# A change to a kernel

A Trainium2 kernel in raw Bass. Each change is traced through the code before it is run; then its result is given, and at the end why.

## The inputs

From the reference program:

~~~python
kernel_name = 'mk_xattn_ffn_d2_seqx_r8_8733a9'
~~~

The reference program's inputs, by name, type and shape:

~~~text
x: float32 [8, 128, 128]
ctx_1024: float32 [8, 128, 128]
L0_xattn_wqg: float32 [128]
L0_xattn_bqg: float32 [128]
L0_xattn_wkg: float32 [128]
L0_xattn_bkg: float32 [128]
L0_xattn_wvg: float32 [128]
L0_xattn_bvg: float32 [128]
L0_xattn_wql: float32 [128]
L0_xattn_bql: float32 [128]
L0_xattn_wkl: float32 [128]
L0_xattn_bkl: float32 [128]
L0_xattn_wvl: float32 [128]
L0_xattn_bvl: float32 [128]
L0_xattn_wp: float32 [128]
L0_xattn_bp: float32 [128]
L0_ffn_sim_matrix: float32 [128, 16]
L0_ffn_gates: float32 [16]
L0_ffn_q_proj: float32 [16, 128, 64]
L0_ffn_k_proj: float32 [16, 128, 64]
L0_ffn_v_proj: float32 [16, 128, 64]
L0_ffn_o_proj: float32 [16, 64, 128]
L1_xattn_Wk: float32 [128, 128]
L1_xattn_bk: float32 [128]
L1_xattn_Wq: float32 [128, 128]
L1_xattn_bq: float32 [128]
L1_xattn_Wc: float32 [128, 128]
L1_xattn_bc: float32 [128]
L1_ffn_Wg: float32 [128, 8]
L1_ffn_W1: float32 [8, 128, 176]
L1_ffn_W2: float32 [8, 128, 176]
L1_ffn_W3: float32 [8, 176, 128]
L1_ffn_Ws1: float32 [128, 352]
L1_ffn_Ws2: float32 [128, 352]
L1_ffn_Ws3: float32 [352, 128]
~~~

## The kernel

This version passes the check below. Parts that the changes do not touch are left out, as marked.

~~~python
import math
from contextlib import ExitStack
import concourse.bass as bass
from concourse import mybir
F32 = mybir.dt.float32
F32R = mybir.dt.float32r
BF16 = mybir.dt.bfloat16
I32 = mybir.dt.int32
U32 = mybir.dt.uint32
ALU = mybir.AluOpType
ACT = mybir.ActivationFunctionType
AX = mybir.AxisListType
NB = 8
T = 128
C = 128
H0, D0 = 4, 32
E0, HD = 16, 64
H1, D1 = 16, 8
E1, HID = 8, 176
HS = 2 * HID
HALF = NB // 2
EPS = 1e-5
NEG = -1e30
RUP = HS + E1 * HID
NSHARED = HS // 128
NROUTED = E1 * HID // 128
NCH = NSHARED + NROUTED + 1
S0_SCALE = C ** -0.5
A_SCALE = HD ** -0.5
S1_SCALE = D1 ** -0.5
Q3 = 4 * NB + 3
NU = 2 * NB
F4 = Q3 + 20
# ... lines 34 to 39 stand in the diff
    a = ap.unsqueeze(axis)
    shape = list(a.shape)
    shape[axis] = n
    return a.to_broadcast(shape)
def build(nc, x_d, ctx_d, ctxT_d, cols_d, rows_d, kv_d, wattn_d, wqkv_d, wo_d, wa_d, wb_d, wdn_d, wg_d, out_d):
    starts, ends = {}, {}
    with ExitStack() as ctx:
        def sb(name, shape, dt=F32):
            t = ctx.enter_context(nc.sbuf_tensor(name, shape, dt))
            ends[name] = nc.sbuf_base
            starts[name] = nc.sbuf_base - math.prod(shape[1:]) * mybir.dt.size(dt)
            return t
        def over(name, shape, dt, under, skip=0):
            at = starts[under] + skip
            assert at + math.prod(shape[1:]) * mybir.dt.size(dt) <= ends[under]
            return nc.alloc_sbuf_tensor_at(name, shape, dt, offset=at)
        def sem(name):
            return ctx.enter_context(nc.semaphore(name))
# ... lines 58 to 71 left out
        wdn = sb("wdn", [128, NCH, C])
        wg = sb("wg", [C, E1])
        ident = sb("ident", [128, 128])
# ... lines 75 to 81 left out
        part8 = sb("part8", [128, E1])
# ... lines 83 to 86 left out
        selw = sb("selw", [128, E1, HID], BF16)
# ... lines 88 to 99 left out
        cm = sb("cm", [C, 2, 2 * HALF])
        cs = sb("cs", [C, 2, 2 * HALF])
        sim2 = sb("sim2", [C, E0])
        simn = sb("simn", [C, E0])
        sgate = sb("sgate", [128, E0])
        lg = sb("lg", [T, NB, E0])
        ga = sb("ga", [T, NB, E0])
        f1 = sb("f1", [T, NB, E0])
        f2 = sb("f2", [T, NB, E0])
        gv = sb("gv", [T, 6, NB])
        best = sb("best", [T, HALF, 8])
        where = sb("where", [T, HALF, 8], U32)
        wheref = sb("wheref", [T, HALF, 2])
        gin = sb("gin", [T, NB, E0])
        gex = sb("gex", [T, NB, E0])
# ... lines 115 to 122 stand in the diff
        qkT = sb("qkT", [HD, 2, 2, T])
        s2 = sb("s2", [T, 2, T])
        mx2 = sb("mx2", [T, NB])
        nmx2 = sb("nmx2", [T, NB])
        den2 = sb("den2", [T, NB])
        rden2 = sb("rden2", [T, NB])
        pn = sb("pn", [T, 2, T])
        pT2 = sb("pT2", [T, 2, T])
        aT = sb("aT", [2 * HD, 2, T])
        m16 = sb("m16", [128, E0])
        mixT = sb("mixT", [2 * HD, E0 // 2, T])
        qf = sb("qf", [T, C])
        qsp = sb("qsp", [T, 16, 4, D1])
        ks = sb("ks", [128, NB, 4, T], F32R)
        qs = sb("qs", [128, NB, 4, T], F32R)
        xn3T = sb("xn3T", [C, T])
        vm = sb("vm", [T, 2, H1, 32])
        ksp = sb("ksp", [T, NB * H1, 4, D1])
        exT = sb("exT", [T, 2, 4, 4 * T])
        negm = sb("negm", [T, 2, 4, 4])
        msp = sb("msp", [T, 4, 32])
        mT = sb("mT", [128, 2, T], F32R)
        ysb = sb("ysb", [128, 4, T])
        ry = sb("ry", [T, H1])
        yq = sb("yq", [T, H1, D1])
        yT = sb("yT", [C, 2, T])
        vT = exT[:, 0, :, :].rearrange("p a n -> p (a n)").rearrange("p (v n) -> p v n", v=2)
        bd = exT[:, 1, :, :].rearrange("p a n -> p (a n)").rearrange("p (f v i n) -> p f v i n", f=2, v=2, i=HALF)
        early = mixT[:, :, :].rearrange("p r t -> p (r t)")
        sc = early[:, 0:512].rearrange("p (f v i e) -> p f v i e", f=2, v=2, i=HALF)
# ... lines 153 to 158 stand in the diff
        walo = over("walo", [C, RUP], F32R, "wa")
        wblo = over("wblo", [C, RUP], F32R, "wb")
        wdlo = over("wdlo", [128, NCH, C], F32R, "wdn")
        wahi = over("wahi", [C, RUP], F32R, "ksp")
        wbhi = over("wbhi", [C, RUP], F32R, "ksp", 4 * RUP)
        wdhi = sb("wdhi", [128, NCH, C], F32R)
        hparts = qs[:, :, :, :].rearrange("p b g t -> p (b g t)").rearrange("p (k n) -> p k n", n=4 * T)
        hhi, hlo = hparts[:, 0:3, :], hparts[:, 3:6, :]
        psum = ctx.enter_context(nc.psum_tensor("psum", [128, 8, 512], F32))
        PB = [psum[:, i, :] for i in (0, 4, 1, 5, 2, 6, 7, 3)]
        score_pair, turned_pair = psum[:, 0:2, :], psum[:, 2:4, :]
        ld_x = [sem(f"ld_x{i}") for i in range(2)]
        ld_ctx = [sem(f"ld_ctx{i}") for i in range(2)]
        ld_vec = sem("ld_vec")
# ... lines 173 to 195 left out
        rb_ready = sem("rb_ready"); hm_ready = sem("hm_ready"); qkv_done = sem("qkv_done")
# ... lines 197 to 199 left out
        mix_ready = sem("mix_ready"); o_ready = sem("o_ready")
        kp_ready = sem("kp_ready"); ksp_ready = sem("ksp_ready"); ksT_ps = sem("ksT_ps"); ks_ready = sem("ks_ready")
        xn3_ready = sem("xn3_ready"); xn3T_ps = sem("xn3T_ps"); xn3T_ready = sem("xn3T_ready")
        qp_ready = sem("qp_ready"); qsp_ready = sem("qsp_ready"); qsT_ps = sem("qsT_ps"); qs_ready = sem("qs_ready")
        vm_ready = sem("vm_ready")
        s3_ready = sem("s3_ready"); mx3_ready = sem("mx3_ready"); msp_ready = sem("msp_ready")
        mT_ps = sem("mT_ps"); mT_ready = sem("mT_ready"); sT_ready = sem("sT_ready"); ex_ready = sem("ex_ready")
        pv_done = sem("pv_done"); y_ready = sem("y_ready"); z_ps = sem("z_ps"); z_used = sem("z_used"); yT_ps = sem("yT_ps")
        yT_ready = sem("yT_ready"); c_ready = sem("c_ready"); x3_stats = sem("x3_stats")
        xn4_ready = sem("xn4_ready"); xn4T_ps = sem("xn4T_ps"); xn4T_ready = sem("xn4T_ready")
        rt_ps = sem("rt_ps"); rt_used = sem("rt_used"); rin_ready = sem("rin_ready"); rex_ready = sem("rex_ready")
        wparts_ready = sem("wparts_ready"); wT_ps = sem("wT_ps"); wT_ready = sem("wT_ready")
        up_ready = sem("up_ready"); gated_ready = sem("gated_ready"); prod_ready = sem("prod_ready")
        hid_ready = sem("hid_ready"); hhi_ready = sem("hhi_ready"); hlo_ready = sem("hlo_ready")
# ... lines 214 to 219 stand in the diff
            return slice(D0 * h, D0 * h + D0)
        def chunk_rows(ch):
            return min(128, RUP - 128 * ch)
        def is_routed(k):
# ... lines 224 to 229 stand in the diff
            return Q3 + 2 * (HALF * hf + HALF - 1) + 10
        def quarter(j):
            return slice(32 * j, 32 * j + 32)
        def score_bank(j):
            return 2 * (j % 2)
        def turned_score_bank(j):
            return 4 + 3 * (j % 2)
        def key_bank(hf):
            return 0 if hf else 5
        def turned_key_bank(b):
            return (6, 7, 7, 3, 7, 3, 7, 3)[b]
        def keys_of(hf):
            return slice(HALF * H1 * hf, HALF * H1 * hf + HALF * H1)
        def query_bank(b):
            return 7 if b < HALF else 6
# ... lines 245 to 251 stand in the diff
            else:
                eng.wait_ge(hid_ready, k + 1)
        block = ctx.enter_context(nc.Block())
        @block.sync
        def _(sp):
            sp.dma_start(xr[:, bs(0), :], x_d[:, bs(0), :]).then_inc(ld_x[0], 16)
            sp.dma_start(cx[:, bs(0), :], ctx_d[:, bs(0), :]).then_inc(ld_ctx[0], 16)
            sp.dma_start(xr[:, bs(1), :], x_d[:, bs(1), :]).then_inc(ld_x[1], 16)
            sp.dma_start(cx[:, bs(1), :], ctx_d[:, bs(1), :]).then_inc(ld_ctx[1], 16)
            sp.dma_start(rowv[:, :], rows_d.partition_broadcast(128)).then_inc(ld_vec, 16)
            sp.dma_start(cxT[:, :], ctxT_d).then_inc(ld_ctxT, 16)
            sp.dma_start(wattn[:, :, :], wattn_d).then_inc(ld_attn, 16)
            sp.dma_start(wqkv[:, :, :], wqkv_d).then_inc(ld_qkv, 16)
            sp.dma_start(wo[:, :, :], wo_d).then_inc(ld_o, 16)
            sp.dma_start(wa[:, :], wa_d).then_inc(ld_up, 16)
            sp.dma_start(wb[:, :], wb_d).then_inc(ld_up, 16)
            sp.dma_start(wg[:, :], wg_d).then_inc(ld_up, 16)
# ... lines 269 to 277 stand in the diff
            steps = [0]
            def link(ins):
                steps[0] += 1
                ins.then_inc(pool_step, 1)
                pool.wait_ge(pool_step, steps[0])
            link(nc.gpsimd.memset(ident[:, :], 0.0))
            nc.gpsimd.affine_select(out=ident[:, :], in_=ident[:, :], compare_op=ALU.not_equal, fill=1.0, base=0,
                                    pattern=[[-1, 128]], channel_multiplier=1).then_inc(c_id, 1)
            nc.gpsimd.memset(m16[:, :], -0.5).then_inc(c_pool, 1)
            nc.gpsimd.iota(orderi[:, :], [[1, E0]], base=0, channel_multiplier=0).then_inc(c_pool, 1)
            def power(dst, src, signal):
                nc.gpsimd.tensor_tensor(dst, src, m16[:, 0:src.shape[1]], ALU.pow).then_inc(signal, 1)
            def rstd_of(n, k, b0, b1):
                pool.wait_ge(ve_ready, n)
                power(rstd[:, k, b0:b1], ve[:, k, b0:b1], rstd_ready)
# ... lines 293 to 297 left out
            link(nc.gpsimd.memset(causal[:, :], 0.0))
# ... lines 299 to 306 left out
            nc.gpsimd.memset(wparts[:, :, :], 0.0).then_inc(zeroed, 1)
            nc.gpsimd.memset(msp[:, :, :], 0.0).then_inc(zeroed, 1)
            link(nc.gpsimd.memset(vm[:, :, :, :], 0.0))
            link(nc.gpsimd.memset(vm[:, :, :, D1:D1 + 1], 1.0))
# ... lines 311 to 321 left out
            def split_weights(ch):
                n = chunk_rows(ch)
                c = slice(128 * ch, 128 * ch + n)
                pool.wait_ge(whi_ready, ch + 1)
                low_part(walo[:, c], wa[:, c], wahi[:, c])
                low_part(wblo[:, c], wb[:, c], wbhi[:, c])
                low_part(wdlo[0:n, ch, :], wdn[0:n, ch, :], wdhi[0:n, ch, :]).then_inc(wlo_ready, 1)
            for b in range(NB):
# ... lines 330 to 333 left out
                if b < NCH // 2:
# ... lines 335 to 340 left out
            def split_hidden(k):
                n = chunk_rows(k % NCH)
# ... lines 343 to 345 left out
                low_part(hlo[0:n, k % 3, :], hid[0:n, k % 2, :], hhi[0:n, k % 3, :]).then_inc(hlo_ready, 1)
            for s in range(Q3, LAST):
# ... lines 348 to 352 left out
                for hf in range(2):
                    if s == tail(hf):
# ... lines 355 to 358 left out
        def _(act):
            act.dma_start(colsim[:, :], cols_d).then_inc(ld_vec, 16)
            for h in range(H0):
                act.dma_start(kv[head_rows(h), :, :].rearrange("p v e -> p (v e)"), kv_d[h, :].partition_broadcast(D0)).then_inc(ld_vec, 16)
# ... lines 363 to 371 left out
            def take_xn2T(hf):
                act.wait_ge(xn2T_ps, hf + 1)
                nc.scalar.activation(xn2T[:, bs(hf), :].rearrange("p b t -> p (b t)"), PB[6 + hf][:, :], ACT.Copy).then_inc(xn2T_ready, 1)
# ... lines 375 to 377 left out
            def take_rwT(hf):
                act.wait_ge(rwT_ps, hf + 1)
                nc.scalar.activation(rwT[:, bs(hf), :].rearrange("p b t -> p (b t)"), PB[7 if hf else 2][:, 0:256].bitcast(BF16), ACT.Copy).then_inc(rwT_ready, 1)
            def high_keys(hf):
                act.wait_ge(kp_ready, hf + 1)
                nc.scalar.activation(ksp[:, keys_of(hf), 0:4:2, :].bitcast(F32R), bc(PB[key_bank(hf)][:, :].rearrange("p (h d) -> p h d", d=D1), 2, 2),
                                     ACT.Copy).then_inc(khi_ready, 1)
            def repeat_low_keys(hf):
                act.wait_ge(klo_ready, hf + 1)
                nc.scalar.activation(ksp[:, keys_of(hf), 3, :], ksp[:, keys_of(hf), 1, :], ACT.Copy).then_inc(ksp_ready, 1)
            def take_ks(b):
                act.wait_ge(ksT_ps, b + 1)
                nc.scalar.activation(ks[:, b, :, :].rearrange("p g t -> p (g t)"), PB[turned_key_bank(b)][:, :], ACT.Copy).then_inc(ks_ready, 1)
# ... lines 391 to 396 left out
            nc.scalar.activation(identb[:, :], ident[:, :], ACT.Copy)
            nc.scalar.activation(sel[:, :, :], bc(part16[:, :], 2, 128), ACT.Copy).then_inc(c_sel, 1)
# ... lines 399 to 408 left out
            def wide_marks():
                nc.scalar.activation(sel2[:, :, :, :].rearrange("p r j d -> p (r j) d"), bc(part16[:, :], 2, HD), ACT.Copy)
                nc.scalar.activation(selw[:, :, :], bc(part8[:, :], 2, HID), ACT.Copy).then_inc(c_sel, 1)
                nc.scalar.activation(sel4[:, :, :], bc(part4[:, :], 2, 128), ACT.Copy).then_inc(c_sel, 1)
            def take_qkv(b):
                act.wait_ge(qkv_done, 4 * b + 4)
# ... lines 415 to 417 left out
                nc.scalar.activation(qk[:, b % 2, :], bank[:, 0:2 * HD], ACT.Copy)
                nc.scalar.activation(v2[:, b % 2, :, :], bc(bank[:, 2 * HD:3 * HD], 1, 2), ACT.Copy).then_inc(qk_ready, 1)
            def take_qkT(b):
# ... lines 421 to 423 left out
                nc.scalar.activation(qkT[:, b % 2, :, :].rearrange("p a t -> p (a t)"), PB[1][0:HD, 0:2 * T], ACT.Copy).then_inc(qkT_ready, 1)
# ... lines 425 to 431 left out
            def take_pT(b):
# ... lines 433 to 435 left out
                nc.scalar.activation(pT2[:, b % 2, :], PB[3][:, 0:T], ACT.Copy).then_inc(pT2_ready, 1)
            def take_aT(b):
# ... lines 438 to 440 left out
                nc.scalar.activation(aT[:, b % 2, :], PB[3][:, 0:T], ACT.Copy).then_inc(aT_ready, 1)
            def take_xn3T(b):
# ... lines 443 to 445 left out
                nc.scalar.activation(xn3T[:, :], PB[query_bank(b)][:, 0:T], ACT.Copy).then_inc(xn3T_ready, 1)
            def take_qs(b):
                act.wait_ge(qsT_ps, b + 1)
                nc.scalar.activation(qs[:, b, :, :].rearrange("p g t -> p (g t)"), PB[query_bank(b)][:, :], ACT.Copy).then_inc(qs_ready, 1)
# ... lines 450 to 455 left out
            def take_mT(b):
# ... lines 457 to 459 left out
                nc.scalar.activation(mT[:, b % 2, :], PB[1][:, 0:T], ACT.Copy).then_inc(mT_ready, 1)
            def take_y(b):
# ... lines 462 to 464 left out
                nc.scalar.activation(ysb[:, :, :].rearrange("p g t -> p (g t)"), PB[3][:, :], ACT.Copy).then_inc(y_ready, 1)
            def take_yT(b):
# ... lines 467 to 469 left out
                nc.scalar.activation(yT[:, b % 2, :], PB[1][:, T:2 * T], ACT.Copy).then_inc(yT_ready, 1)
            def take_x3(b):
                act.wait_ge(x3_stats, b + 1)
                nc.scalar.activation(xr[:, b, :], PB[5][:, 0:C], ACT.Copy).then_inc(x3_ready, 1)
            def take_xn4T(hf):
                act.wait_ge(xn4T_ps, hf + 1)
                nc.scalar.activation(xn4T[:, 512 * hf:512 * hf + 512], PB[router_bank(hf)][:, :], ACT.Copy).then_inc(xn4T_ready, 1)
                act.wait_ge(xn4T_ready, hf + 1)
                nc.scalar.activation(x4hi[:, 512 * hf:512 * hf + 512], xn4T[:, 512 * hf:512 * hf + 512], ACT.Copy).then_inc(x4hi_ready, 1)
            def high_weights(ch):
                n = chunk_rows(ch)
                c = slice(128 * ch, 128 * ch + n)
                if ch == 0:
                    act.wait_ge(ld_up, 48)
                    act.wait_ge(ld_dn, 32)
                    act.wait_ge(ksT_ps, NB)
                nc.scalar.activation(wahi[:, c], wa[:, c], ACT.Copy)
                nc.scalar.activation(wbhi[:, c], wb[:, c], ACT.Copy)
                nc.scalar.activation(wdhi[0:n, ch, :], wdn[0:n, ch, :], ACT.Copy).then_inc(whi_ready, 1)
            def high_hidden(k):
                n = chunk_rows(k % NCH)
                act.wait_ge(hid_ready, k + 1)
                if k >= 3:
                    act.wait_ge(down_done, k - 2)
                nc.scalar.activation(hhi[0:n, k % 3, :], hid[0:n, k % 2, :], ACT.Copy).then_inc(hhi_ready, 1)
            def router_exp(hf):
# ... lines 496 to 503 stand in the diff
                    b_read(act, k - 2)
                n = chunk_rows(k % NCH)
                nc.scalar.activation(gated[0:n, k % 2, :], PB[0 if k % 2 == 0 else 2][0:n, :], ACT.Silu).then_inc(gated_ready, 1)
            def result(hf):
                act.wait_ge(down_done, NCH * (hf + 1))
                nc.scalar.activation(outT[:, hf, :], PB[5 if hf else 6][:, :], ACT.Copy).then_inc(out_ready, 1)
            for s in range(LAST):
                if s - F4 in (NCH + 3, 2 * NCH + 3):
                    result(0 if s - F4 == NCH + 3 else 1)
                if s < 2:
                    take_ks(6 + s)
                if s == 2:
                    wide_marks()
                if s == 5:
# ... lines 518 to 548 left out
                for hf in range(2):
                    if s == tail(hf):
                        take_xn4T(hf)
                    if s == tail(hf) + 2:
# ... lines 553 to 555 left out
                if 0 <= s - W4 < NCH:
                    high_weights(s - W4)
                if 0 <= s - F4 < 2 * NCH:
                    silu(s - F4)
                if 0 <= s - F4 - 1 < 2 * NCH:
                    high_hidden(s - F4 - 1)
        @block.vector
        def _(dve):
            steps = [0]
            def link(ins):
                steps[0] += 1
                ins.then_inc(dve_step, 1)
                dve.wait_ge(dve_step, steps[0])
            V = nc.vector
            def stats(k, b0, b1):
                for b in range(b0, b1):
                    ins = V.bn_stats(st[:, k, b, :], xr[:, b, :])
                link(ins)
                spread_of(k, b0, b1)
            def spread_of(k, b0, b1):
                for b in range(b0, b1):
                    ins = V.bn_aggr(mv[:, k, b, :], st[:, k, b, :])
                link(ins)
                V.tensor_scalar(ve[:, k, b0:b1], mv[:, k, b0:b1, 1], EPS, None, ALU.add).then_inc(ve_ready, 1)
            def normalise(dst, k, b0, b1, n, signal):
                dve.wait_ge(rstd_ready, n)
                for b in range(b0, b1):
                    ins = V.tensor_scalar(dst[:, b, :], xr[:, b, :], mv[:, k, b, 0:1], rstd[:, k, b:b + 1],
                                          ALU.subtract, ALU.mult)
                ins.then_inc(signal, 1)
            def eight_best(e):
                for i in range(HALF):
                    ins = V.max(best[:, i, :], lg[:, i, 0:e])
                link(ins)
            def places(e):
                for i in range(HALF):
                    ins = V.max_index(where[:, i, :], best[:, i, :], lg[:, i, 0:e])
                link(ins)
                link(V.tensor_copy(wheref[:, :, :], where[:, :, 0:2]))
            def two_best(e):
                a, b = f1[:, 0:HALF, 0:e], f2[:, 0:HALF, 0:e]
                V.tensor_tensor(a, bc(wheref[:, :, 0], 2, e), bc(order[:, 0:e], 1, HALF), ALU.is_equal)
                link(V.tensor_tensor(b, bc(wheref[:, :, 1], 2, e), bc(order[:, 0:e], 1, HALF), ALU.is_equal))
                link(V.tensor_tensor(a, a, b, ALU.add))
            def weigh(e, n, mask):
                p = rw[:, 0:n, 0:e]
# ... lines 602 to 608 stand in the diff
                    part = into[:, b0:b0 + n, j * e:j * e + e]
                    ins = V.tensor_copy(part, p)
                    if j < 2:
                        link(ins)
                        link(V.tensor_tensor(p, p, part, ALU.subtract))
                return ins
            def prepare():
                dve.wait_ge(ld_vec, 16 * 6)
                dve.wait_ge(c_ones, 1)
                V.tensor_scalar(wp2[:, :], cols[:, WP:WP + 1], 2.0, None, ALU.mult)
                V.tensor_scalar(rows[:, R_BQ, :], rows[:, R_BQ, :], S1_SCALE, None, ALU.mult)
                V.tensor_scalar(kb[:, 0, :], kv[:, 1, :], float(T), None, ALU.mult)
                V.tensor_scalar(kb[:, 1, :], kv[:, 3, :], float(T), None, ALU.mult)
                V.tensor_tensor(sim2[:, :], sim, sim, ALU.mult).then_inc(sim2_ready, 1)
            def marks():
                dve.wait_ge(c_id, 1)
                V.tensor_reduce(part16[:, :], ident[:, 0:3 * E0].rearrange("p (m e) -> p e m", m=3), AX.X, ALU.add)
                V.tensor_reduce(part8[:, :], ident[:, 0:3 * E1].rearrange("p (m e) -> p e m", m=3), AX.X, ALU.add)
                V.tensor_reduce(part4[:, :], ident[:, :].rearrange("p (j a g) -> p g j a", j=4, a=8)[:, :, :, 0:2], AX.XY, ALU.add).then_inc(c_part, 1)
# ... lines 628 to 630 left out
            def gate_levels():
                dve.wait_ge(egate_ready, 1)
                link(V.tensor_scalar(sgate[:, :], sgate[:, :], 1.0, None, ALU.add))
                V.reciprocal(sgate[:, :], sgate[:, :])
            def key_terms(hf):
                dve.wait_ge(k1_ready, hf + 1)
                for v in range(2):
                    ins = V.tensor_tensor(kw[:, hf, v, :, :], PB[1 + 2 * hf][:, 0:HALF * D0].rearrange("p (b e) -> p b e", e=D0),
                                          bc(kv[:, 2 * v, :], 1, HALF), ALU.mult)
                ins.then_inc(k1_used, 1)
                dve.wait_ge(k1_used, hf + 1)
                for v in range(2):
                    ins = V.tensor_tensor(kw[:, hf, v, :, :], kw[:, hf, v, :, :], bc(kb[:, v, :], 1, HALF), ALU.add)
                link(ins)
                for v, q in enumerate((BQG, BQL)):
                    V.tensor_scalar(kw[:, hf, v, :, :], kw[:, hf, v, :, :], cols[:, q:q + 1], None, ALU.mult)
            def channel_scores(hf, step):
                w = sc[:, hf, :, :, :].rearrange("p v i e -> p (v i) e")
                if step == 0:
# ... lines 650 to 653 left out
                    for v in range(2):
                        V.tensor_tensor(sc[:, hf, v, :, :], qk_sum, bc(kv[:, 2 * v, :], 1, HALF), ALU.mult)
                    for v in range(2):
                        ins = V.tensor_tensor(sc2[:, hf, v, :, :], bc(q_sum, 2, D0), bc(kv[:, 2 * v + 1, :], 1, HALF), ALU.mult)
                    ins.then_inc(s_used, 1)
                if step == 1:
                    dve.wait_ge(s_used, hf + 1)
                    link(V.tensor_tensor(sc[:, hf, :, :, :], sc[:, hf, :, :, :], sc2[:, hf, :, :, :], ALU.add))
                    for v, q in enumerate((WQG, WQL)):
                        ins = V.scalar_tensor_tensor(out=sc[:, hf, v, :, :], in0=sc[:, hf, v, :, :], scalar=cols[:, q:q + 1],
                                                     in1=kw[:, hf, v, :, :], op0=ALU.mult, op1=ALU.add)
                    link(ins)
                if step == 2:
                    link(V.tensor_reduce(cm[:, hf, :], w, AX.X, ALU.max))
                    V.tensor_tensor(w, w, bc(cm[:, hf, :], 2, D0), ALU.subtract).then_inc(sc_ready, 1)
# ... lines 669 to 672 left out
            def channel_softmax(hf):
# ... lines 674 to 677 left out
                link(V.tensor_reduce(cs[:, hf, :], e, AX.X, ALU.add))
                link(V.reciprocal(cs[:, hf, :], cs[:, hf, :]))
                link(V.scalar_tensor_tensor(out=w, in0=e, scalar=wp2[:, 0:1], in1=bc(cs[:, hf, :], 2, D0), op0=ALU.mult, op1=ALU.mult))
# ... lines 681 to 692 left out
            def norms(hf):
                n = hn[:, bs(hf)]
                link(V.tensor_tensor(n, rstd[:, 1, bs(hf)], rstd[:, 1, bs(hf)], ALU.mult))
                link(V.scalar_tensor_tensor(out=n, in0=n, scalar=float(C), in1=mv[:, 1, bs(hf), 1], op0=ALU.mult, op1=ALU.mult))
                V.tensor_scalar(n, n, 1e-24, None, ALU.max).then_inc(hn_ready, 1)
            def gate(hf, step):
                l, g0, mark = lg[:, 0:HALF, :], best[:, :, 0], f1[:, 0:HALF, :]
                if step == 0:
                    dve.wait_ge(lg_ps, hf + 1)
                    dve.wait_ge(rhn_ready, hf + 1)
                    V.tensor_tensor(l, PB[5 if hf else 1][:, 0:HALF * E0].rearrange("p (b e) -> p b e", e=E0),
                                    bc(rhn[:, bs(hf)], 2, E0), ALU.mult).then_inc(lg_used, 1)
                    dve.wait_ge(lg_used, hf + 1)
                    link(V.tensor_tensor(l, l, bc(sgate[:, :], 1, HALF), ALU.subtract))
                    eight_best(E0)
                    link(V.tensor_scalar(gv[:, 5, 0:HALF], g0, 0.0, None, ALU.max))
                    V.scalar_tensor_tensor(out=gin[:, 0:HALF, :], in0=l, scalar=0.0, in1=bc(gv[:, 5, 0:HALF], 2, E0),
                                           op0=ALU.max, op1=ALU.subtract).then_inc(gin_ready, 1)
                if step == 1:
                    places(E0)
                if step == 2:
                    two_best(E0)
                if step == 3:
                    link(V.scalar_tensor_tensor(out=mark, in0=bc(g0, 2, E0), scalar=0.0, in1=mark, op0=ALU.is_le, op1=ALU.mult))
# ... lines 717 to 723 stand in the diff
            V.memset(ones[:, :], 1.0).then_inc(c_ones, 1)
            dve.wait_ge(ld_x[0], 16)
            stats(0, 0, HALF)
            dve.wait_ge(c_pool, 2)
            V.tensor_copy(order[:, :], orderi[:, :])
            marks()
            normalise(xna, 0, 0, HALF, 1, xn1_ready)
            dve.wait_ge(ld_x[1], 16)
            stats(0, HALF, NB)
            prepare()
            key_terms(0)
            sim_norm()
            for step in range(3):
                channel_scores(0, step)
# ... lines 738 to 748 left out
            V.tensor_tensor(simn[:, :], sim, sim2[:, :], ALU.mult).then_inc(simn_ready, 1)
# ... lines 750 to 752 left out
            for step in range(6):
                gate(0, step)
            def scale_hidden(i):
                b, q = i // 4, i % 4
                dve.wait_ge(rb_ready, i + 1)
                if i >= 8:
                    dve.wait_ge(qkv_done, i - 7)
                V.tensor_tensor(hm[:, b % 2, 4 * q:4 * q + 4, :], bc(xn2T[:, b, :], 1, 4),
                                PB[4 if i % 2 == 0 else 6][:, :].rearrange("p (e t) -> p e t", e=4), ALU.mult).then_inc(hm_ready, 1)
            def split(src, dst, hi, lo):
                s4 = bc(src[:, :].rearrange("p (h d) -> p h d", d=D1), 2, 2)
                link(V.tensor_copy(dst[:, :, hi, :].bitcast(F32R), s4))
                return V.tensor_tensor(dst[:, :, lo, :], s4, dst[:, :, hi, :], ALU.subtract)
            def split_q(b):
# ... lines 767 to 769 left out
                link(V.scalar_tensor_tensor(out=qf[:, :], in0=PB[query_bank(b)][:, 0:C], scalar=S1_SCALE, in1=rows[:, R_BQ, :],
                                            op0=ALU.mult, op1=ALU.add))
                split(qf, qsp, slice(0, 2), slice(2, 4)).then_inc(qsp_ready, 1)
            def softmax2_max(b):
# ... lines 774 to 777 left out
                V.tensor_scalar(nmx2[:, b:b + 1], mx2[:, b:b + 1], -A_SCALE, None, ALU.mult).then_inc(nmx_ready, 1)
            def softmax2_norm(b):
                dve.wait_ge(p2_ready, b + 1)
                link(V.reciprocal(rden2[:, b:b + 1], den2[:, b:b + 1]))
                V.tensor_scalar(pn[:, b % 2, :], pn[:, b % 2, :], rden2[:, b:b + 1], None, ALU.mult).then_inc(pn_ready, 1)
            def mix(b, i):
# ... lines 784 to 787 left out
                V.tensor_tensor(mixT[:, 4 * i:4 * i + 4, :], bc(aT[:, b % 2, :], 1, 4),
                                PB[5][:, :].rearrange("p (r t) -> p r t", r=4), ALU.mult).then_inc(mix_ready, 1)
# ... lines 790 to 801 left out
            def split_m(b):
# ... lines 803 to 807 left out
                link(V.tensor_copy(msp[:, :, 0:4].bitcast(F32R), negm[:, b % 2, :, :]))
                V.tensor_tensor(msp[:, :, 4:8], negm[:, b % 2, :, :], msp[:, :, 0:4], ALU.subtract).then_inc(msp_ready, 1)
            def divide(b):
                dve.wait_ge(z_ps, b + 1)
                bank = PB[3][:, :].rearrange("p (h c) -> p h c", c=32)
                link(V.reciprocal(ry[:, :], bank[:, :, D1]))
                if b >= 1:
                    dve.wait_ge(yT_ps, b)
                V.tensor_tensor(yq[:, :, :], bank[:, :, 0:D1], bc(ry[:, :], 2, D1), ALU.mult).then_inc(z_used, 1)
            def after_attention(b):
                dve.wait_ge(c_ready, b + 1)
                V.bn_stats(st[:, 3, b, :], PB[5][:, 0:C]).then_inc(x3_stats, 1)
                dve.wait_ge(x3_stats, b + 1)
                spread_of(3, b, b + 1)
            def route(hf, step):
                if step == 0:
                    dve.wait_ge(rt_ps, hf + 1)
                    V.tensor_copy(lg[:, 0:HALF, 0:E1], PB[router_bank(hf)][:, 0:HALF * E1].rearrange("p (b e) -> p b e", e=E1)).then_inc(rt_used, 1)
                    dve.wait_ge(rt_used, hf + 1)
                    eight_best(E1)
                    V.tensor_tensor(gin[:, 0:HALF, 0:E1], lg[:, 0:HALF, 0:E1], bc(best[:, :, 0], 2, E1), ALU.subtract).then_inc(rin_ready, 1)
                if step == 1:
                    places(E1)
                if step == 2:
                    two_best(E1)
# ... lines 833 to 842 stand in the diff
                bank = PB[7 if k % 2 == 0 else 1][0:n, :]
                dve.wait_ge(gated_ready, k + 1)
                if k >= 2:
                    dve.wait_ge(hlo_ready, k - 1)
                if not is_routed(k):
                    V.tensor_tensor(hid[0:n, k % 2, :], gated[0:n, k % 2, :], bank, ALU.mult).then_inc(hid_ready, 1)
# ... lines 849 to 855 stand in the diff
                dve.wait_ge(down_done, k - 2)
                dve.wait_ge(hlo_ready, k)
                V.tensor_tensor(hlo[0:n, k % 3, :], hid[0:n, k % 2, :], hhi[0:n, k % 3, :].bitcast(F32), ALU.subtract).then_inc(hlo_ready, 1)
            scale_hidden(0)
            scale_hidden(1)
            dve.wait_ge(c_pool, 3)
            for s in range(LAST):
                for b in reversed(range(NB)):
                    if s == 4 * b + 7:
                        softmax2_max(b)
                    if s == 4 * b + 8:
                        softmax2_norm(b)
                    if s == 4 * b + 11:
                        mix(b, 0)
                    if s == 4 * b + 12:
# ... lines 871 to 901 left out
                for hf in range(2):
                    if 0 <= s - tail(hf) - 1 < 3:
                        route(hf, s - tail(hf) - 1)
                    if 0 <= s - tail(hf) - 4 < 2:
                        route_weights(hf, s - tail(hf) - 4)
                if 0 <= s - F4 < 2 * NCH:
                    hidden(s - F4)
                if ON_POOL <= s - F4 - 1 < 2 * NCH:
                    low_hidden(s - F4 - 1)
        @block.tensor
        def _(pe):
            mm = nc.tensor.matmul
            tr = nc.tensor.transpose
# ... lines 915 to 932 left out
            def add_rows(bank, r):
                pe.wait_ge(ld_vec, 16 * 6)
                pe.wait_ge(c_id, 1)
                mm(bank[:, :], ident[:, :], bc(rows[:, r, :], 1, HALF), start=True, stop=False)
# ... lines 937 to 946 left out
            def turn_keys(b):
# ... lines 948 to 956 left out
                for g in range(4):
                    heads = ksp[:, H1 * b + 4 * g:H1 * b + 4 * g + 4, :, :].rearrange("p j a d -> p (j a d)")
                    last = tr(PB[turned_key_bank(b)][:, T * g:T * g + T], heads, ident[:, :])
# ... lines 960 to 968 left out
            def turn_x2(hf):
                pe.wait_ge(ks_ready, 7 if hf else 1)
                pe.wait_ge(xn2_ready, hf + 1)
                for i in range(HALF):
                    last = tr(PB[6 + hf][:, T * i:T * i + T], xnb[:, HALF * hf + i, :], ident[:, :])
# ... lines 974 to 983 left out
            def turn_rw(hf):
# ... lines 985 to 989 left out
                for i in range(HALF):
                    last = tr(PB[7 if hf else 2][:, 0:256].bitcast(BF16)[:, T * i:T * i + T], parts[:, HALF * hf + i, :], identb[:, :])
# ... lines 992 to 1027 left out
            def project(i):
# ... lines 1029 to 1038 left out
                last.then_inc(qkv_done, 1)
            def turn_qk(b):
# ... lines 1041 to 1045 left out
                tr(PB[1][0:HD, 0:T], qk[:, b % 2, 0:HD], ident[:, :])
                tr(PB[1][0:HD, T:2 * T], qk[:, b % 2, HD:2 * HD], ident[:, :]).then_inc(qkT_ps, 1)
# ... lines 1048 to 1050 left out
            def turn_p(b):
# ... lines 1052 to 1056 left out
                tr(PB[3][:, 0:T], pn[:, b % 2, :], ident[:, :]).then_inc(pT2_ps, 1)
# ... lines 1058 to 1080 left out
            def turn_x3(b):
# ... lines 1082 to 1088 left out
                tr(PB[query_bank(b)][:, 0:T], xna[:, b, :], ident[:, :]).then_inc(xn3T_ps, 1)
# ... lines 1090 to 1092 left out
            def turn_q(b):
                pe.wait_ge(qsp_ready, b + 1)
                for g in range(4):
                    last = tr(PB[query_bank(b)][:, T * g:T * g + T], qsp[:, 4 * g:4 * g + 4, :, :].rearrange("p j a d -> p (j a d)"), ident[:, :])
# ... lines 1097 to 1109 left out
            def turn_m(b):
# ... lines 1111 to 1115 left out
                tr(PB[1][:, 0:T], msp[:, :, :].rearrange("p j c -> p (j c)"), ident[:, :]).then_inc(mT_ps, 1)
# ... lines 1117 to 1143 left out
            def turn_y(b):
                pe.wait_ge(y_ready, b + 1)
                for g in range(4):
                    last = tr(PB[3][:, T * g:T * g + T], ysb[:, g, :], ident[:, :])
                last.then_inc(z_ps, 1)
            def turn_divided(b):
# ... lines 1150 to 1152 left out
                tr(PB[1][:, T:2 * T], yq[:, :, :].rearrange("p h d -> p (h d)"), ident[:, :]).then_inc(yT_ps, 1)
            def bring_x(b):
# ... lines 1155 to 1159 left out
                mm(PB[5][:, 0:C], ident[:, :], xr[:, b, :], start=True, stop=False)
# ... lines 1161 to 1163 left out
            def turn_x4(hf):
                if hf:
                    pe.wait_ge(x3_ready, NB)
                else:
                    pe.wait_ge(qs_ready, NB)
                pe.wait_ge(xn4_ready, HALF * hf + HALF)
                for i in range(HALF):
                    last = tr(PB[router_bank(hf)][:, T * i:T * i + T], xnb[:, HALF * hf + i, :], ident[:, :])
                last.then_inc(xn4T_ps, 1)
            def router(hf):
                pe.wait_ge(xn4T_ready, hf + 1)
                if hf == 0:
                    pe.wait_ge(ld_up, 48)
                for i in range(HALF):
                    b = HALF * hf + i
                    last = mm(PB[router_bank(hf)][:, E1 * i:E1 * i + E1], xn4T[:, T * b:T * b + T], wg[:, :], start=True, stop=True)
# ... lines 1180 to 1185 stand in the diff
                last.then_inc(wT_ps, 1)
            def up(k):
                hf, ch = k // NCH, k % NCH
                n = chunk_rows(ch)
                c0 = 128 * ch
                cols4 = slice(512 * hf, 512 * hf + 512)
                def three(bank, hi, lo):
                    for j, (w, x) in enumerate(((hi, x4hi), (hi, x4lo), (lo, x4hi))):
                        last = mm(bank[0:n, :], w[:, c0:c0 + n], x[:, cols4], start=(j == 0), stop=(j == 2))
                    return last
                if k < 2:
                    pe.wait_ge(mx3_ready, NU)
                    pe.wait_ge(ex_ready, NU)
                    if k == 1:
                        pe.wait_ge(mT_ready, NB)
                        pe.wait_ge(yT_ready, NB)
                else:
                    pe.wait_ge(gated_ready, k - 1)
                    b_read(pe, k - 2)
                pe.wait_ge(x4lo_ready, hf + 1)
                if hf == 0:
# ... lines 1207 to 1219 stand in the diff
            def down(k):
                hf, ch = k // NCH, k % NCH
# ... lines 1222 to 1229 stand in the diff
                    last = mm(bank[:, :], w[0:n, ch, :], h[0:n, k % 3, :], start=(ch == 0 and j == 0), stop=(ch == NCH - 1 and j == 2))
                last.then_inc(down_done, 1)
                if ch == 0:
                    pe.wait_ge(x3_ready, HALF * (hf + 1))
                    for i in range(HALF):
                        mm(bank[:, T * i:T * i + T], xr[:, HALF * hf + i, :], ident[:, :], start=False, stop=False)
            spread(0)
            spread(1)
            for s in range(LAST):
                if s < 2:
                    turn_keys(6 + s)
                if s == 2:
                    attend_channels(1)
                if s == 5:
# ... lines 1244 to 1289 left out
                for hf in range(2):
                    if s == tail(hf):
                        turn_x4(hf)
                    if s == tail(hf) + 1:
# ... lines 1294 to 1296 left out
                if 0 <= s - F4 < 2 * NCH:
                    up(s - F4)
                if 0 <= s - F4 - 3 < 2 * NCH:
                    down(s - F4 - 3)
def kernel(**inputs):
# ... lines 1302 to 1309 left out
    laid = {
# ... lines 1311 to 1313 left out
        "cols": np.stack([a[xa + n] for n in ("wqg", "bqg", "wql", "bql", "wvg", "bvg", "wvl", "bvl", "wp")] + list(a[fa + "sim_matrix"].T), axis=1),
        "rows": np.concatenate([a[xa + "bp"], a[xb + "bc"], a[xb + "bk"], a[xb + "bq"], a[fa + "gates"]]),
# ... lines 1316 to 1319 left out
        "wa": np.concatenate([a[fb + "Ws1"][:, :first], a[fb + "W1"].transpose(1, 0, 2).reshape(C, E1 * HID), a[fb + "Ws1"][:, first:]], axis=1),
        "wb": np.concatenate([a[fb + "Ws2"][:, :first], a[fb + "W2"].transpose(1, 0, 2).reshape(C, E1 * HID), a[fb + "Ws2"][:, first:]], axis=1),
        "wdn": np.concatenate([a[fb + "Ws3"][:first], a[fb + "W3"].reshape(E1 * HID, C), a[fb + "Ws3"][first:]], axis=0),
# ... lines 1323 to 1326 left out
    for name, v in laid.items():
        v = np.ascontiguousarray(v)
        arrays[f"{name}_dram"] = v
        args.append(nc.dram_tensor(f"{name}_dram", v.shape, mybir.dt.from_np(v.dtype), kind="ExternalInput").ap())
    out = nc.dram_tensor("out_dram", (C, NB * T), F32, kind="ExternalOutput").ap()
# ... lines 1332 to 1334 left out
~~~

## The check

Each version is built for the chip and then run in the instruction-level simulator with its race detector on. The run must end, and the outputs must be finite and agree with the reference within bounds. A version can fail by a data race, a semaphore race, a deadlock, NaN or inf, wrong values, a read of memory that it has not written, or a refusal by the build. The simulator fills memory that was never written with NaN and refuses most reads of bytes that still belong to an earlier tile.

## Change 1, to the kernel above

~~~diff
--- before.py
+++ after.py
@@ -34,6 +34,7 @@
 W4 = 14
 LAST = F4 + 2 * NCH + 4
 ON_POOL = 2 * NCH - 2
+BY_PE = 3
 WQG, BQG, WQL, BQL, WVG, BVG, WVL, BVL, WP = range(9)
 R_BP, R_BC, R_BK, R_BQ = range(4)
 def bc(ap, axis, n):
@@ -115,8 +116,8 @@
         rw = sb("rw", [T, NB, E0])
         parts = sb("parts", [T, NB, 128], BF16)
         rwT = sb("rwT", [128, NB, T], BF16)
-        wparts = sb("wparts", [T, NB, 128], BF16)
-        wT = sb("wT", [128, NB * T], BF16)
+        wparts = sb("wparts", [T, HALF, 128], BF16)
+        wT = sb("wT", [128, HALF * T], BF16)
         hm = sb("hm", [C, 2, E0, T])
         qk = sb("qk", [T, 2, 2 * HD])
         v2 = sb("v2", [T, 2, 2, HD])
@@ -153,6 +154,10 @@
         sc2 = early[:, 512:1024].rearrange("p (f v i e) -> p f v i e", f=2, v=2, i=HALF)
         ff = hm[:, :, :, :].rearrange("p a e t -> p (a e t)").rearrange("p (k n) -> p k n", n=4 * T)
         gated, hid = ff[:, 0:2, :], ff[:, 2:4, :]
+        ww = ff[:, 4:8, :]
+        ww_d = nc.dram_tensor("ww_rows", (2 * E1, HALF * T), F32, kind="Internal").ap()
+        wwT = sb("wwT", [E1 * HALF, 2, T])
+        rww = sb("rww", [T, E1, HALF])
         outT = xna[:, :, :].rearrange("p b c -> p (b c)").rearrange("p (h n) -> p h n", h=2)
         x4hi = over("x4hi", [C, NB * T], F32R, "wqkv")
         x4lo = over("x4lo", [C, NB * T], F32R, "wqkv", 4 * NB * T)
@@ -214,6 +219,8 @@
         x4hi_ready = sem("x4hi_ready"); x4lo_ready = sem("x4lo_ready")
         whi_ready = sem("whi_ready"); wlo_ready = sem("wlo_ready"); down_done = sem("down_done")
         out_ready = sem("out_ready"); stored = sem("stored")
+        ww_ready = sem("ww_ready"); wwT_ps = sem("wwT_ps"); wwT_ready = sem("wwT_ready"); ww_stored = sem("ww_stored")
+        ld_ww = [sem(f"ld_ww{i}") for i in range(4)]
         def bs(hf):
             return slice(HALF * hf, HALF * hf + HALF)
         def head_rows(h):
@@ -224,6 +231,14 @@
             return NSHARED <= k % NCH < NSHARED + NROUTED
         def n_routed(k):
             return NROUTED * (k // NCH) + min(max(k % NCH + 1 - NSHARED, 0), NROUTED)
+        def experts_of(r):
+            u = 128 * ((r - 1) % NROUTED)
+            while u < 128 * ((r - 1) % NROUTED) + 128:
+                n = min(HID - u % HID, 128 - u % 128)
+                yield u // HID, u % 128, n
+                u += n
+        def ww_loaded(r):
+            return 16 * sum(len(list(experts_of(i))) for i in range(BY_PE + 1, r + 1) if i % 4 == r % 4)
         def routed_chunk(r):
             return (r - 1) // NROUTED * NCH + NSHARED + (r - 1) % NROUTED
         def tail(hf):
@@ -245,7 +260,7 @@
         def router_bank(hf):
             return 5 if hf else 6
         def weights_in(hf):
-            return tail(hf) + 6 + 3 * hf
+            return tail(hf) + 6
         def b_read(eng, k):
             if is_routed(k):
                 eng.wait_ge(prod_ready, n_routed(k))
@@ -269,9 +284,30 @@
             full = RUP // 128
             sp.dma_start(wdn[:, 0:full, :], wdn_d[0:full * 128, :].rearrange("(k p) c -> p k c", p=128)).then_inc(ld_dn, 16)
             sp.dma_start(wdn[0:RUP - full * 128, full, :], wdn_d[full * 128:RUP, :]).then_inc(ld_dn, 16)
-            for hf in range(2):
+            def store_ww(hf):
+                sp.wait_ge(wwT_ready, hf + 1)
+                sp.dma_start(ww_d[E1 * hf:E1 * hf + E1, :].rearrange("e (b t) -> (e b) t", t=T), wwT[:, hf, :]).then_inc(ww_stored, 16)
+                sp.wait_ge(ww_stored, 16 * (hf + 1))
+            def load_ww(r):
+                if r > BY_PE + 4:
+                    sp.wait_ge(hid_ready, routed_chunk(r - 4) + 1)
+                else:
+                    sp.wait_ge(qkv_done, 4 * NB)
+                for e, p, n in experts_of(r):
+                    sp.dma_start(ww[p:p + n, r % 4, :], ww_d[E1 * ((r - 1) // NROUTED) + e, :].partition_broadcast(n)).then_inc(ld_ww[r % 4], 16)
+            def store_out(hf):
                 sp.wait_ge(out_ready, hf + 1)
                 sp.dma_start(out_d[:, 512 * hf:512 * hf + 512], outT[:, hf, :]).then_inc(stored, 16)
+            store_ww(0)
+            for r in range(BY_PE + 1, NROUTED + 1):
+                load_ww(r)
+            store_ww(1)
+            for r in range(NROUTED + 1, NROUTED + 5):
+                load_ww(r)
+            store_out(0)
+            for r in range(NROUTED + 5, 2 * NROUTED + 1):
+                load_ww(r)
+            store_out(1)
             sp.wait_ge(stored, 32)
         @block.gpsimd
         def _(pool):
@@ -496,8 +532,12 @@
                 act.wait_ge(rin_ready, hf + 1)
                 nc.scalar.activation(gex[:, 0:HALF, 0:E1], gin[:, 0:HALF, 0:E1], ACT.Exp).then_inc(rex_ready, 1)
             def take_wT(hf):
-                act.wait_ge(wT_ps, hf + 1)
-                nc.scalar.activation(wT[:, 512 * hf:512 * hf + 512], PB[router_bank(hf)][:, 0:256].bitcast(BF16), ACT.Copy).then_inc(wT_ready, 1)
+                if hf == 0:
+                    act.wait_ge(wT_ps, 1)
+                act.wait_ge(wwT_ps, hf + 1)
+                nc.scalar.activation(wwT[:, hf, :], PB[router_bank(hf)][0:E1 * HALF, 256:256 + T], ACT.Copy).then_inc(wwT_ready, 1)
+                if hf == 0:
+                    nc.scalar.activation(wT[:, :], PB[router_bank(hf)][:, 0:256].bitcast(BF16), ACT.Copy).then_inc(wT_ready, 1)
             def silu(k):
                 act.wait_ge(up_ready, k + 1)
                 if k >= 2:
@@ -602,7 +642,7 @@
                 link(V.tensor_tensor(p, gex[:, 0:n, 0:e], mask, ALU.mult))
                 link(V.tensor_reduce(gv[:, 4, 0:n], p, AX.X, ALU.add))
                 link(V.reciprocal(gv[:, 5, 0:n], gv[:, 4, 0:n]))
-                link(V.tensor_tensor(p, p, bc(gv[:, 5, 0:n], 2, e), ALU.mult))
+                return V.tensor_tensor(p, p, bc(gv[:, 5, 0:n], 2, e), ALU.mult)
             def three_parts(e, n, into, b0):
                 p = rw[:, 0:n, 0:e]
                 for j in range(3):
@@ -717,7 +757,7 @@
                     link(V.scalar_tensor_tensor(out=f2[:, 0:HALF, :], in0=l, scalar=0.0, in1=mark, op0=ALU.is_gt, op1=ALU.max))
                 if step == 4:
                     dve.wait_ge(gex_ready, hf + 1)
-                    weigh(E0, HALF, f2[:, 0:HALF, :])
+                    link(weigh(E0, HALF, f2[:, 0:HALF, :]))
                 if step == 5:
                     dve.wait_ge(zeroed, 2)
                     three_parts(E0, HALF, parts, HALF * hf).then_inc(parts_ready, 1)
@@ -833,10 +873,14 @@
             def route_weights(hf, step):
                 if step == 0:
                     dve.wait_ge(rex_ready, hf + 1)
-                    weigh(E1, HALF, f1[:, 0:HALF, 0:E1])
-                if step == 1:
+                    link(weigh(E1, HALF, f1[:, 0:HALF, 0:E1]))
+                    if hf:
+                        dve.wait_ge(wwT_ps, 1)
+                    V.tensor_copy(rww[:, :, :].rearrange("p e b -> p b e"), rw[:, 0:HALF, 0:E1]).then_inc(ww_ready, 1)
+                if step == 1 and hf == 0:
+                    dve.wait_ge(ww_ready, 1)
                     dve.wait_ge(zeroed, 3)
-                    three_parts(E1, HALF, wparts, HALF * hf).then_inc(wparts_ready, 1)
+                    three_parts(E1, HALF, wparts, 0).then_inc(wparts_ready, 1)
             def hidden(k):
                 ch = k % NCH
                 n = chunk_rows(ch)
@@ -849,7 +893,12 @@
                     return
                 V.tensor_tensor(hid[:, k % 2, :], gated[:, k % 2, :], bank, ALU.mult).then_inc(prod_ready, 1)
                 dve.wait_ge(prod_ready, n_routed(k))
-                V.tensor_tensor(hid[:, k % 2, :], hid[:, k % 2, :], PB[3 if n_routed(k) % 2 == 1 else 4][:, :], ALU.mult).then_inc(hid_ready, 1)
+                if n_routed(k) <= BY_PE:
+                    weights = PB[3 if n_routed(k) % 2 == 1 else 4][:, :]
+                else:
+                    dve.wait_ge(ld_ww[n_routed(k) % 4], ww_loaded(n_routed(k)))
+                    weights = ww[:, n_routed(k) % 4, :]
+                V.tensor_tensor(hid[:, k % 2, :], hid[:, k % 2, :], weights, ALU.mult).then_inc(hid_ready, 1)
             def low_hidden(k):
                 n = chunk_rows(k % NCH)
                 dve.wait_ge(hhi_ready, k + 1)
@@ -1180,6 +1229,10 @@
                 last.then_inc(rt_ps, 1)
             def turn_w(hf):
                 pe.wait_ge(rt_used, hf + 1)
+                pe.wait_ge(ww_ready, hf + 1)
+                tr(PB[router_bank(hf)][0:E1 * HALF, 256:256 + T], rww[:, :, :].rearrange("p e b -> p (e b)"), ident[:, :]).then_inc(wwT_ps, 1)
+                if hf:
+                    return
                 pe.wait_ge(wparts_ready, hf + 1)
                 for i in range(HALF):
                     last = tr(PB[router_bank(hf)][:, 0:256].bitcast(BF16)[:, T * i:T * i + T], wparts[:, HALF * hf + i, :], identb[:, :])
@@ -1207,13 +1260,13 @@
                     pe.wait_ge(wlo_ready, ch + 1)
                 three(PB[0 if k % 2 == 0 else 2], wahi, walo)
                 last = three(PB[7 if k % 2 == 0 else 1], wbhi, wblo)
-                if is_routed(k):
+                if is_routed(k) and n_routed(k) <= BY_PE:
                     r = n_routed(k)
                     if r == 1:
                         pe.wait_ge(z_used, NB)
                     if r >= 3:
                         pe.wait_ge(hid_ready, routed_chunk(r - 2) + 1)
-                    pe.wait_ge(wT_ready, hf + 1)
+                    pe.wait_ge(wT_ready, 1)
                     last = mm(PB[3 if r % 2 == 1 else 4][:, :], selw[:, :, :].rearrange("p e j -> p (e j)")[:, c0 - 128 * NSHARED:c0 - 128 * NSHARED + 128],
                               wT[:, 512 * hf:512 * hf + 512], start=True, stop=True)
                 last.then_inc(up_ready, 1)
@@ -1222,8 +1275,10 @@
                 n = chunk_rows(ch)
                 bank = PB[5 if hf else 6]
                 pe.wait_ge(hhi_ready, k + 1)
-                if ch == 0:
-                    pe.wait_ge(wT_ready, hf + 1)
+                if k == 0:
+                    pe.wait_ge(wT_ready, 1)
+                if k == NCH:
+                    pe.wait_ge(wwT_ready, 2)
                 for j, (w, h) in enumerate(((wdhi, hhi), (wdlo, hhi), (wdhi, hlo))):
                     if j == 2:
                         pe.wait_ge(hlo_ready, k + 1)
~~~

### Trace

1. Hunks in order.
- Constants: `BY_PE = 3`.
- Buffers: `wparts` shrinks to HALF batches and `wT` to 512 columns.
- Views and new names: `ww` is `ff[:, 4:8, :]`, the second half of `hm`; DRAM `ww_d` is (16, 512); `wwT` is [32, 2, 128]; `rww` is [128, 8, 4].
- Semaphores: `ww_ready`, `wwT_ps`, `wwT_ready`, `ww_stored`, `ld_ww[0..3]`.
- Helpers `experts_of` and `ww_loaded`; `weights_in(1)` moves three steps earlier.
- SP: weight stores and broadcast loads are interleaved with the output stores.
- ACT `take_wT`: copies `wwT` for both halves, `wT` only for half 0.
- DVE: `weigh` returns its last instruction; `route_weights` fills `rww`; `hidden` multiplies by PSUM or `ww`.
- PE: `turn_w` gains an fp32 transpose; `up` builds weights only for r <= 3; the waits in `down` change.

2. Constants. HS = 352, NSHARED = 2, NROUTED = 1408/128 = 11, NCH = 14, Q3 = 35, F4 = 55. tail is 51 and 59, so `weights_in` is 57 and 65. `n_routed(2)` = 1, `n_routed(12)` = 11, `n_routed(16)` = 12, `n_routed(26)` = 22. `routed_chunk` inverts these: r=4 gives 5, r=12 gives 16.

3. Space. `wparts` and `wT` each lose 1024 bytes per partition; `wwT` adds 1024 and `rww` adds 128. The net is 896 bytes less.

4. Does `rww` hold the right bytes? `link(weigh(...))` completes `rw` before `V.tensor_copy(rww[...]"p e b -> p b e", rw[:, 0:HALF, 0:E1])`; both sides are [128,4,8]. For half 0, `three_parts` subtracts in `rw`, but only after `dve.wait_ge(ww_ready, 1)`. For half 1, the rewrite of `rww` waits `wwT_ps` >= 1, which the PE's read of half 0 signals. The other caller of `weigh`, `gate` step 4, is also wrapped in `link`, so its lost inner link is restored.

5. The transpose. `tr(PB[router_bank(hf)][0:32, 256:384], rww "p (e b)", ident)` takes [128,32] to [32,128] in fp32, with row 4e+b. The bank was read by DVE as router logits, and `rt_used` >= hf+1 covers that. For half 0 the bf16 transposes use words 0:256, so the ranges are disjoint. A transpose may clear accumulation bits in its bank, but no accumulation group is open there: `down(0)` and `down(14)` come later with `start` on j=0.

6. Does ACT collide with the PE in bank PB[6]? For half 0, `act.wait_ge(wT_ps, 1)` precedes both copies, and `wT_ps` comes from the last transpose. For half 1 there is one transpose, and `wwT_ps` >= 2 follows it. `down(0)` then writes PB[6] after `wT_ready` >= 1. Only the second ACT copy carries that increment; can the first still be reading? The Trainium skill's PSUM page states the ScalarE queue is strict FIFO, and the first copy is ahead in it. `down(14)` writes PB[5] after `wwT_ready` >= 2. Both banks are released properly.

7. `turn_w(1)` at step 65 instead of 68: its operands come from DVE `route_weights(1, 0)` at step 63, ahead of `hidden(8)` there. `turn_x4(1)` had waited `x3_ready` NB, so PB[5] is free of the residual work, and half 0 of `down` uses PB[6]. The call lines of `turn_w` and `take_wT` are left out; `weights_in` is the only printed hint of their step.

8. DRAM round trip. The store maps `ww_d` rows "e (b t) -> (e b) t" to 32 rows of 128, matching row 4e+b; strides 512 and 128 with four b merge into one. SP waits `ww_stored` >= 16, then 32, before any load of that half. The Trainium skill's DMA page says the full increment means the data has landed, so the loads see it. Half 1 writes rows 8..15, never those read by half 0's loads.

9. Expert split. r=4: u=384, expert 2, 384%176=32, n=min(144,128)=128, one piece at partition 0. r=5: u=512, n=min(16,128)=16 of expert 2; then u=528, expert 3, partition 16, n=112. r=11: u=1280, expert 7, n=128. r=12 restarts at expert 0 with row base 8. All 128 partitions of a slot are filled, in the order of the `wa` columns.

10. Slot reuse and counts. r=4..7 go to slots 0..3 after `qkv_done` >= 32, when every `hm` read by `project` has finished; earlier DVE writes of `hm` precede those reads. r=8 waits `hid_ready` >= 6, i.e. `hidden(5)`, the reader of slot 0. r=16 waits 17, the reader r=12. `ww_loaded(8)` is the sum of pieces for r=4 and r=8 times 16. Can a later load's increments fill the count early? The load for r+4 is issued only after r was consumed, and the pieces of r are all awaited together. No early completion can satisfy the wait.

11. Deadlock? SP order: store 0, loads 4..11, store 1, loads 12..15, output 0, loads 16..22, output 1. Load 11 needs `hid_ready` >= 9, which is `hidden(8)`; it uses r=7, loaded without a reuse wait. Store 1 needs `wwT_ready` 2: DVE at step 63, PE and ACT at step 65 before `up(10)` and `silu(10)`. ACT's earlier work reaches `high_hidden(8)` at step 64, which needs `hid_ready` 9 and `down_done` 6. None of these wait on r=12.

12. Output 0 needs `result(0)`, ACT step 72, after `down(13)` at PE step 71. Before it ACT needs `high_hidden(15)`, so `hid_ready` 16, and r=11 at most. Load 15 needs `hid_ready` 13. Load 16 needs 17, that is `hidden(16)` with r=12, issued already. `hidden(20)`, the first to need r=16, comes after. The chain advances; the last, load 22, waits for r=18 at chunk 22. No cycle.

13. PE path for r=1..3: `wT` needs only `wT_ready` 1 and columns 0:512 with hf=0. r=3 reuses PB[3] after `hid_ready` >= 3. `wparts` uses indices 0..3, inside its new shape. For r >= 4 the `up_ready` increment falls on the last `three` matmul, so `last` is defined.

14. DVE operands: `hid` and `ww` are both SBUF, fp32, partition 0, [128,512]. The product is linked by `prod_ready` before the second multiply. `hid_ready` still increments once per chunk. For r >= 4 weights now reach DVE as fp32 rather than three bf16 parts, so values stay at least as close.

15. Weighing: every new write has a wait before its reader and every reuse a wait on its reader. The riskiest access is the broadcast DMA into `ww[p:p + n, r % 4, :]`; `sp.wait_ge(hid_ready, routed_chunk(r - 4) + 1)` and the `ld_ww` total close it. Residual doubt lies in the left-out call sites and the internal DRAM tensor. The forecast is a pass.

Verdict before the run: it passes the check (chance of passing: 85 in 100).

### Result

The version passed the check.

## Why change 1 passed

A near version failed with a data race:

~~~text
PsumBankConflict: PSUM bank conflict (core 0): Activation READ(psum) and the earlier PE WRITE(psum) both use PSUM bank 7, partitions 0-31, and nothing orders them: the earlier instruction is PE instruction #1254 and engine Activation is only synchronized with PE instructions through #1250.
Prior Instruction I-3696 :  PE Matmult out=[dt.bfloat16@psum_set+7552:[[8192, 128], [1, 128]]] in=[dt.bfloat16@identb_set:[[128, 128], [1, 128]], dt.bfloat16@wparts_set+384:[[512, 128], [1, 128]]] start_tensor_calc=True stop_tensor_calc=True is_transpose=True tile_size=(128, 128) tile_position=(0, 0)  update:S[wT_ps]++1
[cut]
~~~

From that version to this one:

~~~diff
--- before.py
+++ after.py
@@ -533,8 +533,9 @@
                 nc.scalar.activation(gex[:, 0:HALF, 0:E1], gin[:, 0:HALF, 0:E1], ACT.Exp).then_inc(rex_ready, 1)
             def take_wT(hf):
+                if hf == 0:
+                    act.wait_ge(wT_ps, 1)
                 act.wait_ge(wwT_ps, hf + 1)
                 nc.scalar.activation(wwT[:, hf, :], PB[router_bank(hf)][0:E1 * HALF, 256:256 + T], ACT.Copy).then_inc(wwT_ready, 1)
                 if hf == 0:
-                    act.wait_ge(wT_ps, 1)
                     nc.scalar.activation(wT[:, :], PB[router_bank(hf)][:, 0:256].bitcast(BF16), ACT.Copy).then_inc(wT_ready, 1)
             def silu(k):
~~~

The change could most easily have broken in `take_wT(0)`. In `turn_w(0)` the PE first issues the fp32 transpose into `PB[router_bank(hf)][0:E1 * HALF, 256:256 + T]`, which increments `wwT_ps`, and then four bf16 transposes into words 0:256 of the same bank, the last of which increments `wT_ps`. The columns are disjoint, but the PSUM page makes the bank and 32-partition quadrant the unit of conflict, not the address.

`wwT_ps` alone therefore does not free the bank for ACT. The passing version puts `act.wait_ge(wT_ps, 1)` ahead of the `wwT` copy, so both copies start after the PE's last write.

In the near version that wait stood after the first copy. Its message names a PE transpose of `wparts` with `S[wT_ps]++1` and an Activation read, in bank 7, partitions 0-31. ACT was synchronized only through PE #1250 while that write is #1254: four instructions later, which fits the four bf16 transposes following the `wwT_ps` one. The read's own line is cut, but in the near version the `wT` copy already waits for `wT_ps`; the read left unordered is the `wwT` copy, whose 32 rows are partitions 0-31. For half 1, `turn_w` returns after the single transpose, so `wwT_ps` is enough.

On a chip. No chip run of this version is shown, and a pass in the simulator leaves that open.

The trace in hindsight. The forecast was right. Step 6 decided it: it asked whether ACT meets the PE in the router bank and closed it with `act.wait_ge(wT_ps, 1)` preceding both copies. Step 15 nevertheless ranked the broadcast DMA into `ww` as riskiest; the near run shows the bank was the tighter place.

Step 5 is true that the ranges are disjoint, but that alone gives no safety against ACT: the unit is bank × quadrant; step 6 supplies the order.

Recounted: `experts_of` pieces for r=4, 5, 11, `hid_ready` 6 for r=8 and 17 for r=16, and the 896-byte saving all hold.

Steps 7 and 10 rested partly on left-out lines: the call sites of `turn_w` and `take_wT`, and the body of `project`. The pass settles these doubts and the internal DRAM tensor for the simulator only.

To carry over. When a change puts a second PE result into a PSUM bank that another engine evacuates, check that the reader waits for the PE's last write in that bank and quadrant, or that the PE's later write waits for the read, even where the columns differ.
